# FFN combine moved from the vector engine to accumulating matmuls with diagonal weights; attention shift and root split by chunk

A Trainium2 kernel in raw Bass, reviewed for correctness before it was run.

## The reference

~~~python
import numpy as np
import jax
import jax.numpy as jnp
def _softmax(x, axis=-1):
    return jax.nn.softmax(x, axis=axis)
def _gelu(x):
    return jax.nn.gelu(x, approximate=True)
def _silu(x):
    return jax.nn.silu(x)
def _sigmoid(x):
    return jax.nn.sigmoid(x)
def _layernorm(x, axis=-1, eps=1e-05):
    m = jnp.mean(x, axis=axis, keepdims=True)
    v = jnp.var(x, axis=axis, keepdims=True)
    return (x - m) / jnp.sqrt(v + eps)
def _scatter_add(tgt, idx, src, axis=0):
    return tgt.at[idx].add(src)
def _segment_sum(src, seg, n):
    return jax.ops.segment_sum(src, seg, n)
kernel_name = 'mk_macaron_d1_jaxref_r8_f735e7'
def setup_inputs(seed: int=0):
    np.random.seed(seed)
    _w = jnp.asarray
    def _L0_attn_setup():
        import jax, jax.numpy as jnp
        import numpy as np
        D_MODEL = 128
        N_HEADS = 16
        D_HEAD = D_MODEL // N_HEADS
        EPS = 1e-06
        B, N = (1, 256)
        def _phi(x):
            return jax.nn.elu(x) + 1.0
        def _split_heads(y, b, n):
            return y.reshape(b, n, N_HEADS, D_HEAD).transpose(0, 2, 1, 3)
        key = jax.random.key(seed)
        ks = jax.random.split(key, 10)
        s = 1.0 / np.sqrt(D_MODEL)
        return {'x': jax.random.normal(ks[0], (B, N, D_MODEL), dtype=jnp.float32), 'mask': jnp.tril(jnp.ones((N, N), dtype=bool)), 'Wq': jax.random.normal(ks[1], (D_MODEL, D_MODEL), dtype=jnp.float32) * s, 'bq': jax.random.normal(ks[2], (D_MODEL,), dtype=jnp.float32) * s, 'Wk': jax.random.normal(ks[3], (D_MODEL, D_MODEL), dtype=jnp.float32) * s, 'bk': jax.random.normal(ks[4], (D_MODEL,), dtype=jnp.float32) * s, 'Wv': jax.random.normal(ks[5], (D_MODEL, D_MODEL), dtype=jnp.float32) * s, 'bv': jax.random.normal(ks[6], (D_MODEL,), dtype=jnp.float32) * s, 'Wo': jax.random.normal(ks[7], (D_MODEL, D_MODEL), dtype=jnp.float32) * s, 'bo': jax.random.normal(ks[8], (D_MODEL,), dtype=jnp.float32) * s}
    _L0_attn_in = _L0_attn_setup()
    def _L0_ffn_setup():
        import jax, jax.numpy as jnp
        import numpy as np
        NUM_EXPERTS = 8
        TOP_K = 2
        B, S, D, DF = (4, 256, 128, 512)
        key = jax.random.key(seed)
        ks = jax.random.split(key, 5)
        scale_in = 1.0 / np.sqrt(D)
        scale_ff = 1.0 / np.sqrt(DF)
        return {'x': jax.random.normal(ks[0], (B, S, D), dtype=jnp.float32), 'Wg': jax.random.normal(ks[1], (D, NUM_EXPERTS), dtype=jnp.float32) * scale_in, 'W1': jax.random.normal(ks[2], (NUM_EXPERTS, D, DF), dtype=jnp.float32) * scale_in, 'b1': jnp.zeros((NUM_EXPERTS, DF), dtype=jnp.float32), 'W2': jax.random.normal(ks[3], (NUM_EXPERTS, DF, D), dtype=jnp.float32) * scale_ff, 'b2': jnp.zeros((NUM_EXPERTS, D), dtype=jnp.float32)}
    _L0_ffn_in = _L0_ffn_setup()
    _d = {'L0_attn_x': _L0_attn_in['x'], 'L0_attn_mask': _L0_attn_in['mask'], 'L0_attn_Wq': _L0_attn_in['Wq'], 'L0_attn_bq': _L0_attn_in['bq'], 'L0_attn_Wk': _L0_attn_in['Wk'], 'L0_attn_bk': _L0_attn_in['bk'], 'L0_attn_Wv': _L0_attn_in['Wv'], 'L0_attn_bv': _L0_attn_in['bv'], 'L0_attn_Wo': _L0_attn_in['Wo'], 'L0_attn_bo': _L0_attn_in['bo'], 'L0_ffn_Wg': _L0_ffn_in['Wg'], 'L0_ffn_W1': _L0_ffn_in['W1'], 'L0_ffn_b1': _L0_ffn_in['b1'], 'L0_ffn_W2': _L0_ffn_in['W2'], 'L0_ffn_b2': _L0_ffn_in['b2']}
    _x0 = _d['L0_attn_x']
    _d['L0_attn_x'] = jax.random.normal(jax.random.fold_in(jax.random.key(seed), 1), (1, 2048, 128), dtype=_x0.dtype)
    del _x0
    return _d
def reference(L0_attn_x, L0_attn_mask, L0_attn_Wq, L0_attn_bq, L0_attn_Wk, L0_attn_bk, L0_attn_Wv, L0_attn_bv, L0_attn_Wo, L0_attn_bo, L0_ffn_Wg, L0_ffn_W1, L0_ffn_b1, L0_ffn_W2, L0_ffn_b2):
    def _L0_attn_ref(x, mask, Wq, bq, Wk, bk, Wv, bv, Wo, bo):
        import jax, jax.numpy as jnp
        import numpy as np
        D_MODEL = 128
        N_HEADS = 16
        D_HEAD = D_MODEL // N_HEADS
        EPS = 1e-06
        B, N = (1, 256)
        def _phi(x):
            return jax.nn.elu(x) + 1.0
        def _split_heads(y, b, n):
            return y.reshape(b, n, N_HEADS, D_HEAD).transpose(0, 2, 1, 3)
        b, n, _ = x.shape
        q = _phi(_split_heads(x @ Wq.T + bq, b, n))
        k = _phi(_split_heads(x @ Wk.T + bk, b, n))
        v = _split_heads(x @ Wv.T + bv, b, n)
        kv = jnp.einsum('bhnd,bhne->bhnde', k, v)
        kv_prefix = jnp.cumsum(kv, axis=2)
        k_prefix = jnp.cumsum(k, axis=2)
        numer = jnp.einsum('bhnd,bhnde->bhne', q, kv_prefix)
        denom = jnp.einsum('bhnd,bhnd->bhn', q, k_prefix)[..., None]
        out_heads = numer / (denom + EPS)
        merged = out_heads.transpose(0, 2, 1, 3).reshape(b, n, D_MODEL)
        return merged @ Wo.T + bo
    def _L0_ffn_ref(x, Wg, W1, b1, W2, b2):
        import jax, jax.numpy as jnp
        import numpy as np
        NUM_EXPERTS = 8
        TOP_K = 2
        B, S, D, DF = (4, 256, 128, 512)
        gate_logits = jnp.einsum('bsd,de->bse', x, Wg)
        top_w, top_i = jax.lax.top_k(gate_logits, TOP_K)
        top_w = jax.nn.softmax(top_w.astype(jnp.float32), axis=-1).astype(x.dtype)
        onehot = jax.nn.one_hot(top_i, NUM_EXPERTS, dtype=x.dtype)
        w_per_expert = jnp.einsum('bske,bsk->bse', onehot, top_w)
        results = jnp.zeros_like(x)
        for i in range(NUM_EXPERTS):
            h = jax.nn.gelu(jnp.einsum('bsd,df->bsf', x, W1[i]) + b1[i])
            out_i = jnp.einsum('bsf,fd->bsd', h, W2[i]) + b2[i]
            results = results + w_per_expert[..., i:i + 1] * out_i
        return results
    x = L0_attn_x
    x = x + 0.5 * _L0_ffn_ref(_layernorm(x, axis=-1), L0_ffn_Wg, L0_ffn_W1, L0_ffn_b1, L0_ffn_W2, L0_ffn_b2)
    x = x + _L0_attn_ref(_layernorm(x, axis=-1), L0_attn_mask, L0_attn_Wq, L0_attn_bq, L0_attn_Wk, L0_attn_bk, L0_attn_Wv, L0_attn_bv, L0_attn_Wo, L0_attn_bo)
    x = x + 0.5 * _L0_ffn_ref(_layernorm(x, axis=-1), L0_ffn_Wg, L0_ffn_W1, L0_ffn_b1, L0_ffn_W2, L0_ffn_b2)
    return x
_drawn_inputs = setup_inputs
def setup_inputs(seed=0):
    import zlib
    import numpy as np
    out = dict(_drawn_inputs(seed))
    spreads = {'L0_ffn_b1': (0.0, 0.1), 'L0_ffn_b2': (0.0, 0.1)}
    factors = {'L0_attn_bq': 22.089, 'L0_attn_bk': 26.072, 'L0_attn_Wq': 3.116}
    for name, (base, spread) in spreads.items():
        noise = np.random.default_rng([zlib.crc32(name.encode()), seed]).standard_normal(out[name].shape)
        drawn = base * np.exp(spread * noise) if base else spread * noise
        out[name] = jnp.asarray(drawn.astype(out[name].dtype))
    for name, factor in factors.items():
        out[name] = (out[name] * factor).astype(out[name].dtype)
    return out
~~~

## The kernel before

This version passed the check below.

Parts that the change does not touch are left out, as marked.

~~~python
from contextlib import ExitStack
import concourse.bass as bass
from concourse import mybir
F32 = mybir.dt.float32
F32R = mybir.dt.float32r
BF16 = mybir.dt.bfloat16
I32 = mybir.dt.int32
U32 = mybir.dt.uint32
ALU = mybir.AluOpType
ACT = mybir.ActivationFunctionType
AX = mybir.AxisListType
P = 128
RING = 3
def at_least(eng, sem, value):
    if isinstance(value, int) and value <= 0:
        return
    eng.wait_ge(sem, value)
def macaron_kernel(nc, x_d, Wa, ba, Wg, W1b, W2, b2, out_d):
    T, D = x_d.shape[1], x_d.shape[2]
    E, DF = W2.shape[0], W2.shape[1]
    H, DH = 16, D // 16
    NT = T // P
    FC = DF // P
    TOPK = 2
    NS = (TOPK * T + E * (P - 1)) // P
    QD = 3 * D
    VE = DH + 1
    LN_EPS, ATT_EPS = 1e-5, 1e-6
    CH = 4
    WARM_COUNTS, WARM_HOTS, WARM_INVERSE, WARM_EXPERTS, WARM_ATTENTION, WARM_PROJECT = 8, 4, 4, 8, 9, 4
    NC = NT // CH
    KT = TOPK * NT
    HOTS = ((0, 8), (8, 16), (16, 20))
    ACT_Q, POOL_Q = 20, 30
    assert D == P and NS % RING == 0 and T & (T - 1) == 0
    with ExitStack() as ctx:
        def sb(name, shape, dt=F32):
            return ctx.enter_context(nc.sbuf_tensor(name, shape, dt))
        def sem(name):
            return ctx.enter_context(nc.semaphore(name))
        banks = ctx.enter_context(nc.psum_tensor("banks", [P, 8, 512], F32))
# ... lines 42 to 125 left out
        gap_exp = sb("gap_exp", [P, NT])
        gap_den = sb("gap_den", [P, NT])
        half_w = sb("half_w", [P, TOPK, NT])
        xg = sb("xg", [P, RING, P])
        xgT = sb("xgT", [P, RING, P])
        h_pre = sb("h_pre", [P, RING, DF])
        h_act = sb("h_act", [P, RING, DF])
        y_tile = sb("y_tile", [P, RING, P])
        y_back = sb("y_back", [P, TOPK, NT, P])
        xa = sb("xa", [P, 2, P])
        xaT = sb("xaT", [P, 2, P])
        neg = sb("neg", [P, 2, 2 * P])
        expo = sb("expo", [P, 2, 2 * P])
        qk = sb("qk", [P, 2, 2 * P])
        vx = sb("vx", [P, 2, VE, H])
        qT = sb("qT", [P, 2, P])
        kv = sb("kv", [P, 2, DH, P])
        state = sb("state", [P, H * VE])
        state_raw = sb("state_raw", [P, H * VE])
# ... lines 145 to 150 left out
        mT = sb("mT", [P, 2, P])
        xn_rows = [nc.dram_tensor(f"xn_rows{f}", [T, D], F32).ap() for f in range(2)]
        y_rows = [nc.dram_tensor(f"y_rows{f}", [TOPK * T + NS * P, D], F32).ap() for f in range(2)]
        x_in = [sem(f"x_in{c}") for c in range(NC)]
        wg_in, w2_in, b2_in, attn_in = map(sem, ("wg_in", "w2_in", "b2_in", "attn_in"))
        w1b_in = [sem(f"w1b_in{r}") for r in range(RING)]
        experts_ready, expert_w_ready = sem("experts_ready"), sem("expert_w_ready")
        b2_blk_ready, w_all_ready, w_allT_ps, w_allT_sb = map(
            sem, ("b2_blk_ready", "w_all_ready", "w_allT_ps", "w_allT_sb"))
        b2_ps, b2_added, x_mid = sem("b2_ps"), sem("b2_added"), sem("x_mid")
        const_step, consts, blank_ready = sem("const_step"), sem("consts"), sem("blank_ready")
        center_ready, fold_ps, fold_sb, bo_added = map(sem, ("center_ready", "fold_ps", "fold_sb", "bo_added"))
        shift_step = sem("shift_step")
        dve_step = sem("dve_step")
        var_ready, std_ready, shift_ready = sem("var_ready"), sem("std_ready"), sem("shift_ready")
        xn_ready, xn_stored = sem("xn_ready"), sem("xn_stored")
        xnT_ps, xnT_sb, logits_ps = sem("xnT_ps"), sem("xnT_sb"), sem("logits_ps")
        chosen_ready, counts_ps, before_ps = sem("chosen_ready"), sem("counts_ps"), sem("before_ps")
        stats_ready = sem("stats_ready")
        att_var, att_rstd, ln3_root, ln3_step, ln3_ready = map(
            sem, ("att_var", "att_rstd", "ln3_root", "ln3_step", "ln3_ready"))
        hi_ready, pair_ready = sem("hi_ready"), sem("pair_ready")
        x_first, inter_ps = sem("x_first"), sem("inter_ps")
        hot_ready, back_ps, table_ready = sem("hot_ready"), sem("back_ps"), sem("table_ready")
        lo_ready, off_ready, act_hot_ready = sem("lo_ready"), sem("off_ready"), sem("act_hot_ready")
        gap_ready, gap_exp_ready = sem("gap_ready"), sem("gap_exp_ready")
        gathered = [sem(f"gathered{r}") for r in range(RING)]
        scattered = [sem(f"scattered{r}") for r in range(RING)]
        xg_ps, xg_sb, h_ps, h_biased, h_gelu = map(sem, ("xg_ps", "xg_sb", "h_ps", "h_biased", "h_gelu"))
        y_ps, y_sb = map(sem, ("y_ps", "y_sb"))
        y_loaded = [[sem(f"y_loaded{k}_{c}") for c in range(NC)] for k in range(TOPK)]
        xa_sb, xa_ps, xaT_sb, qkv_ps = map(sem, ("xa_sb", "xa_ps", "xaT_sb", "qkv_ps"))
# ... lines 183 to 185 left out
        prod_sb, local_sb, nd_sb, den_sb, rden_sb = map(sem, ("prod_sb", "local_sb", "nd_sb", "den_sb", "rden_sb"))
        merged_sb, m_ps, mT_sb, proj_ps, x_attn = map(sem, ("merged_sb", "m_ps", "mT_sb", "proj_ps", "x_attn"))
        x_final, out_stored = sem("x_final"), sem("out_stored")
        spare_ready = sem("spare_ready")
        xg_bank = banks[:, 0, 0:P]
        def y_bank(r): return banks[:, 5 + r, 0:P]
        def h_bank(r): return banks[:, 2 + r, :]
        w_allT_bank = banks[:, 1, 0:P]
        def xnT_bank(c): return banks[:, 2 + c, :]
        PARTS = (((0, NT // 2), (NT // 2, NT)), ((0, NT - 2), (NT - 2, NT)))
        def logit_bank(f, k):
            bank, first = (((6, 0), (0, 0)), ((3, H * VE), (0, 0)))[f][k]
            return banks[:, bank, first:first + NT * E]
        def parts_done(f, k):
            return len(PARTS[0]) * f + k + 1
        before_bank = banks[:, 7, 0:NT * E]
        count_bank = banks[:, 1, 0:E]
        back_bank = banks[:, 0, 0:2 * NS]
        prefix_bank = banks[:, 0:3, 0:VE // 3 * P]
        qkv_bank = banks[:, 4, 0:QD]
        xa_bank, qT_bank, xn_bank = banks[:, 5, 0:P], banks[:, 5, P:2 * P], banks[:, 4, QD:QD + P]
        def xn_tail_bank(t): return banks[:, (1, 2, 4, 5)[t % 4], 0:P]
        inter_bank = banks[:, 3, 0:H * VE]
        proj_bank, m_bank = banks[:, 6, 0:P], banks[:, 6, P:2 * P]
# ... lines 210 to 220 left out
        def _(sp):
# ... lines 222 to 231 left out
            for f in range(2):
                if f == 0:
                    rows = xn_rows[0].rearrange("(t p) d -> p t d", p=P)
                    for c in range(NC):
                        sp.wait_ge(xn_ready, CH * (c + 1))
                        sp.dma_start(rows[:, c * CH:(c + 1) * CH, :], xn[:, c * CH:(c + 1) * CH, :]).then_inc(xn_stored, 16)
                else:
                    rows = xn_rows[1].rearrange("(t p) d -> p t d", p=P)
                    for c in range(NC):
                        sp.wait_ge(xn_ready, NT + CH * (c + 1))
                        sp.dma_start(rows[:, c * CH:(c + 1) * CH, :], xn[:, c * CH:(c + 1) * CH, :]).then_inc(xn_stored, 16)
                sp.wait_ge(experts_ready, f + 1)
                base = NS * f
                def stage(i, r):
                    e = sp.value_load(expert_i[0:1, bass.ds(i, 1)], min_val=0, max_val=E - 1)
                    at_least(sp, h_ps, base + i - RING + 1)
                    at_least(sp, h_biased, base + i - RING + 1)
                    sp.dma_start(w1b[:, r, :], W1b[bass.ds(e, 1), :, :].rearrange("a p n -> (a p) n")).then_inc(w1b_in[r], 16)
                slots(sp, stage)
                for r in range(RING):
                    sp.wait_ge(scattered[r], 16 * (NS // RING) * (f + 1))
                back_rows = y_rows[f][0:TOPK * T, :].rearrange("(k t p) d -> k p t d", k=TOPK, p=P)
                for c in range(NC):
                    for k in range(TOPK):
                        sp.dma_start(y_back[:, k, c * CH:(c + 1) * CH, :],
                                     back_rows[k, :, c * CH:(c + 1) * CH, :]).then_inc(y_loaded[k][c], 16)
            out_v = out_d[0].rearrange("(t p) d -> p t d", p=P)
            for c in range(NC):
                sp.wait_ge(x_final, CH * (c + 1))
                sp.dma_start(out_v[:, c * CH:(c + 1) * CH, :], x[:, c * CH:(c + 1) * CH, :]).then_inc(out_stored, 16)
            sp.wait_ge(out_stored, 16 * NC)
        @block.gpsimd
        def _(pool):
            g = nc.gpsimd
            g.memset(ident[:, :], 0.0).then_inc(const_step, 1)
            g.memset(tri[:, :], 1.0).then_inc(const_step, 1)
            g.memset(strict_bf[:, :], 1.0).then_inc(const_step, 1)
            g.memset(before[:, :, :], 1.0).then_inc(const_step, 1)
            g.memset(head_mask[:, :, :], 1.0).then_inc(const_step, 1)
            pool.wait_ge(const_step, 5)
            g.affine_select(out=ident[:, :], in_=ident[:, :], compare_op=ALU.not_equal, fill=1.0, base=0,
                            pattern=[[-1, P]], channel_multiplier=1).then_inc(consts, 1)
# ... lines 274 to 282 left out
            g.iota(full_tiles[:, :], pattern=[[P, NT]], base=0, channel_multiplier=0, **flt).then_inc(consts, 1)
            g.iota(pair_no[:, :], pattern=[[1, TOPK * NT]], base=1, channel_multiplier=0, **flt).then_inc(consts, 1)
            g.iota(own_lane[:, :], pattern=[[0, 1]], base=0, channel_multiplier=1, **flt).then_inc(consts, 1)
            g.affine_select(out=tri[:, :], in_=tri[:, :], compare_op=ALU.is_ge, fill=0.0, base=0,
# ... lines 287 to 314 left out
            def ffn_moves(f):
                for a in range(0, KT, KT // 4):
                    pool.wait_ge(hi_ready, 2 * f + 2 * a // KT + 1)
                    b = a + KT // 4
                    g.tensor_tensor(hi_val[:, a:b, 1, :], hi_hot[:, a:b, :],
                                    pair_no[:, a:b].unsqueeze(2).to_broadcast([P, KT // 4, NS]), ALU.mult).then_inc(pair_ready, 1)
                for q in range(POOL_Q, KT):
                    g.tensor_scalar(lo_hot[:, q, :], lane_no[:, :], lo_f[:, q:q + 1], None,
                                    ALU.is_equal).then_inc(pair_ready, 1)
                pool.wait_ge(xn_stored, 16 * NC * (f + 1))
                pool.wait_ge(table_ready, f + 1)
                lag = 7
                for n in range(NS + lag):
# ... lines 328 to 332 left out
                        ).then_inc(gathered[n % RING], 16)
                    i = n - lag
                    if i >= 0:
                        pool.wait_ge(y_sb, NS * f + i + 1)
                        g.indirect_dma_start(
                            out=y_rows[f][:, :],
                            out_offset=bass.IndirectOffsetOnAxis(ap=dst_row[:, i:i + 1], axis=0),
                            in_=y_tile[:, i % RING, :], in_offset=None,
                        ).then_inc(scattered[i % RING], 16)
            def reciprocal_root(k, a, b):
                pool.wait_ge(att_var, k + 1)
                g.tensor_tensor(rstd[:, a:b], var[:, a:b], minus_half[:, a:b], ALU.pow).then_inc(att_rstd, 1)
            ffn_moves(0)
            reciprocal_root(0, 0, CH)
            def outer(i):
                r = i % 2
                pool.wait_ge(phi_sb, i + 1)
                pool.wait_ge(v_sb, i + 1)
                at_least(pool, prefix_ps, i - 1)
                k4 = qk[:, r, P:2 * P].rearrange("p (h d) -> p h d", h=H).unsqueeze(1).to_broadcast([P, DH, H, DH])
                v4 = vx[:, r, 0:DH, :].unsqueeze(3).to_broadcast([P, DH, H, DH])
                o4 = kv[:, r, :, :].rearrange("p e (h d) -> p e h d", h=H)
                g.tensor_tensor(o4, k4, v4, ALU.mult).then_inc(kv_sb, 1)
            def ln3_moments(b):
                t = b * CH
                pool.wait_ge(stats_ready, NT + t + CH)
                at_least(pool, ln3_ready, b)
                st = stats[:, t:t + CH, :]
                g.tensor_tensor(halves_3[:, :, :], st[:, :, 1:3], st[:, :, 4:6], ALU.add).then_inc(ln3_step, 1)
                g.tensor_tensor(apart_3[:, :], st[:, :, 1], st[:, :, 4], ALU.subtract).then_inc(ln3_step, 1)
                pool.wait_ge(ln3_step, b * 7 + 2)
                g.tensor_tensor(halves_3[:, :, :], halves_3[:, :, :], halves_scale[:, :, :], ALU.mult).then_inc(ln3_step, 1)
                g.tensor_tensor(apart_quarter_3[:, :], apart_3[:, :], quarter[:, :], ALU.mult).then_inc(ln3_step, 1)
                pool.wait_ge(ln3_step, b * 7 + 4)
                g.tensor_tensor(apart_3[:, :], apart_3[:, :], apart_quarter_3[:, :], ALU.mult).then_inc(ln3_step, 1)
                g.tensor_tensor(var_3[:, :], halves_3[:, :, 1], eps[:, :], ALU.add).then_inc(ln3_step, 1)
                pool.wait_ge(ln3_step, b * 7 + 6)
                g.tensor_tensor(var_3[:, :], var_3[:, :], apart_3[:, :], ALU.add).then_inc(ln3_step, 1)
            def ln3_roots(b):
                t = b * CH
                pool.wait_ge(ln3_step, b * 7 + 7)
                g.tensor_tensor(rstd_3[:, t:t + CH], var_3[:, :], minus_half[:, 0:CH], ALU.pow).then_inc(ln3_root, 1)
                pool.wait_ge(ln3_root, b + 1)
                g.tensor_tensor(shift_3[:, t:t + CH], halves_3[:, :, 0], rstd_3[:, t:t + CH], ALU.mult).then_inc(ln3_ready, 1)
            def add_bo(j):
                pool.wait_ge(xa_sb, 2 * j + 2)
                x2 = x[:, 2 * j:2 * j + 2, :]
                g.tensor_tensor(x2, x2, w_fold[:, QD:].unsqueeze(1).to_broadcast([P, 2, P]), ALU.add).then_inc(bo_added, 1)
            def own_heads(i):
                pool.wait_ge(raw_sb, i + 1)
                pool.wait_ge(inter_ps, i + 1)
                g.tensor_tensor(state[:, :], state_raw[:, :], head_mask[:, :, :].rearrange("p e h -> p (e h)"),
                                ALU.mult).then_inc(state_sb, 1)
            for i in range(NT):
                outer(i)
                if i == 0:
                    reciprocal_root(1, CH, NT)
                    pool.wait_ge(fold_sb, 2)
                if i % 2 == 0:
                    add_bo(i // 2)
                if i > CH and i % CH == 3:
                    ln3_moments(i // CH - 1)
                if i > 2 * CH and i % CH == 1:
                    ln3_roots(i // CH - 2)
                if 0 < i:
                    own_heads(i - 1)
# ... lines 399 to 403 left out
        def _(act):
            s = nc.scalar
            def ffn(f):
# ... lines 407 to 414 left out
                if f == 0:
                    act.wait_ge(fold_ps, 1)
                    s.copy(wg_mid[:, :], banks[:, 1, 0:E]).then_inc(fold_sb, 1)
                    s.copy(w_fold[:, :], banks[:, 7, :]).then_inc(fold_sb, 1)
                act.wait_ge(lo_ready, f + 1)
                for q in range(ACT_Q, POOL_Q):
# ... lines 421 to 427 left out
                act.wait_ge(gap_ready, f + 1)
                s.activation(gap_exp[:, :], gap[:, :], ACT.Exp).then_inc(gap_exp_ready, 1)
                s.activation(warm[:, f, 1:2], tri[:, 0:1], ACT.Gelu_apprx_tanh)
                base = NS * f
                def rows(i, r):
                    act.wait_ge(xg_ps, base + i + 1)
                    at_least(act, h_ps, base + i - RING + 1)
                    s.copy(xgT[:, r, :], xg_bank).then_inc(xg_sb, 1)
                def step(i, r, lead=True):
                    if lead:
                        rows(i + 2, (r + 2) % RING)
                    act.wait_ge(h_biased, base + i + 1)
                    at_least(act, y_ps, base + i - RING + 1)
                    s.activation(h_act[:, r, :], h_pre[:, r, :], ACT.Gelu_apprx_tanh).then_inc(h_gelu, 1)
                rows(0, 0)
                rows(1, 1)
                for r in range(RING):
                    step(r, r)
                with act.Fori(1, NS // RING - 1) as j:
                    for r in range(RING):
                        step(j * RING + r, r)
                for r in range(RING):
                    step(NS - RING + r, r, lead=(r + 2 < RING))
                if f == 0:
                    s.activation(warm[:, f, 2:3], tri[:, 0:1], ACT.Exp)
                act.wait_ge(w_allT_ps, f + 1)
                s.copy(w_allT[:, :], w_allT_bank).then_inc(w_allT_sb, 1)
            ffn(0)
            def norm_3(t):
                act.wait_ge(ln3_ready, t // CH + 1)
                s.activation(xn[:, t, :], x[:, t, :], ACT.Identity,
                             bias=shift_3[:, t:t + 1], scale=rstd_3[:, t:t + 1]).then_inc(xn_ready, 1)
            def turned_3(t, bank):
                act.wait_ge(xnT_ps, NC + t + 1)
                s.copy(xnT[:, (t % 2) * P:(t % 2 + 1) * P], bank).then_inc(xnT_sb, 1)
            def norm(i):
                if i == CH:
                    act.wait_ge(shift_ready, 2)
                at_least(act, xa_ps, i - 1)
                s.activation(xa[:, i % 2, :], x[:, i, :], ACT.Identity,
                             bias=shift[:, i:i + 1], scale=rstd[:, i:i + 1]).then_inc(xa_sb, 1)
            def pre(i):
                r = i % 2
                act.wait_ge(xa_ps, i + 1)
                at_least(act, qkv_ps, i - 1)
                s.copy(xaT[:, r, :], xa_bank).then_inc(xaT_sb, 1)
                act.wait_ge(qkv_ps, i + 1)
                at_least(act, exp_sb, i - 1)
                s.activation(neg[:, r, :], qkv_bank[:, 0:2 * P], ACT.Relu, scale=-1.0).then_inc(neg_sb, 1)
                at_least(act, kv_sb, i - 1)
                at_least(act, state_ps, i - 1)
                s.copy(vx[:, r, 0:DH, :], qkv_bank[:, 2 * P:QD].rearrange("p (h d) -> p d h", h=H)).then_inc(v_sb, 1)
                if i >= 4:
                    turned_3(i - 4, xn_bank)
                act.wait_ge(neg_sb, i + 1)
                at_least(act, phi_sb, i - 1)
                s.activation(expo[:, r, :], neg[:, r, :], ACT.Exp, scale=-1.0).then_inc(exp_sb, 1)
            def post(i):
                act.wait_ge(m_ps, i + 1)
                at_least(act, proj_ps, i - 1)
                s.copy(mT[:, i % 2, :], m_bank).then_inc(mT_sb, 1)
            act.wait_ge(consts, 14)
            act.wait_ge(shift_ready, 1)
            norm(0)
            norm(1)
            pre(0)
            pre(1)
            norm(2)
            NORM_LAG = 2 * CH + 3
            for i in range(NT):
                act.wait_ge(qT_ps, i + 1)
                at_least(act, inter_ps, i - 1)
# ... lines 500 to 521 left out
        def _(dve):
            v = nc.vector
            steps = [0]
            def link(ins):
                steps[0] += 1
                ins.then_inc(dve_step, 1)
                dve.wait_ge(dve_step, steps[0])
            def variance(a, b, done):
                me, mo = stats[:, a:b, 1], stats[:, a:b, 4]
                v.tensor_tensor(m_sum[:, a:b], me, mo, ALU.add).then_inc(dve_step, 1)
                v.tensor_tensor(v_sum[:, a:b], stats[:, a:b, 2], stats[:, a:b, 5], ALU.add).then_inc(dve_step, 1)
                steps[0] += 2
                link(v.tensor_tensor(m_dif[:, a:b], me, mo, ALU.subtract))
                v.tensor_scalar(mean[:, a:b], m_sum[:, a:b], 0.5, None, ALU.mult).then_inc(dve_step, 1)
                steps[0] += 1
                link(v.scalar_tensor_tensor(out=v_dif[:, a:b], in0=m_dif[:, a:b], scalar=0.25, in1=m_dif[:, a:b],
                                            op0=ALU.mult, op1=ALU.mult))
                link(v.scalar_tensor_tensor(out=v_dif[:, a:b], in0=v_sum[:, a:b], scalar=1.0 / D, in1=v_dif[:, a:b],
                                            op0=ALU.mult, op1=ALU.add))
                v.tensor_scalar(var[:, a:b], v_dif[:, a:b], LN_EPS, None, ALU.add).then_inc(done, 1)
            def attention_shift(k, a, b):
                dve.wait_ge(att_rstd, k + 1)
                v.scalar_tensor_tensor(out=shift[:, a:b], in0=mean[:, a:b], scalar=-1.0, in1=rstd[:, a:b],
                                       op0=ALU.mult, op1=ALU.mult).then_inc(shift_step, 1)
                dve.wait_ge(shift_step, k + 1)
                v.tensor_scalar(shift[:, a:b], shift[:, a:b], 1.0, None, ALU.add).then_inc(shift_ready, 1)
            def gate_and_route(f):
                if f == 0:
                    dve.wait_ge(consts, 14)
                for k, (a, b) in enumerate(PARTS[f]):
# ... lines 552 to 615 left out
                v.scalar_tensor_tensor(out=empty[:, :], in0=back[:, NS:2 * NS], scalar=0.0, in1=spare_row[:, :],
                                       op0=ALU.is_equal, op1=ALU.mult).then_inc(dve_step, 1)
                steps[0] += 1
                link(v.scalar_tensor_tensor(out=row_f[:, :], in0=back[:, NS:2 * NS], scalar=float(P), in1=back[:, 0:NS],
# ... lines 620 to 622 left out
                v.tensor_scalar(src_row[:, :], dst_row[:, :], T - 1, None, ALU.bitwise_and).then_inc(table_ready, 1)
                v.tensor_scalar(expert_w[:, :], expert_f[:, :], float(E - 1), float(DF), ALU.min, ALU.mult).then_inc(expert_w_ready, 1)
                both = logit[:, :, :].unsqueeze(1).to_broadcast([P, TOPK, NT, E])
                link(v.tensor_tensor(picked[:, :, :, :], is_rank[:, :, :, :], both, ALU.mult))
                link(v.tensor_reduce(top[:, :, :], picked[:, :, :, :], AX.X, ALU.add))
                if f == 0:
                    v.tensor_tensor(gap[:, :], top[:, 1, :], top[:, 0, :], ALU.subtract).then_inc(gap_ready, 1)
                else:
                    link(v.tensor_tensor(gap[:, :], top[:, 1, :], top[:, 0, :], ALU.subtract))
                    dve.wait_ge(ln3_ready, NC)
                    v.tensor_tensor(gap[:, :], gap[:, :], rstd_3[:, :], ALU.mult).then_inc(gap_ready, 1)
                dve.wait_ge(gap_exp_ready, f + 1)
                link(v.tensor_scalar(gap_den[:, :], gap_exp[:, :], 1.0, 2.0, ALU.add, ALU.mult))
                link(v.reciprocal(half_w[:, 0, :], gap_den[:, :]))
                link(v.tensor_tensor(half_w[:, 1, :], half_w[:, 0, :], gap_exp[:, :], ALU.mult))
                link(v.tensor_tensor(w_pair[:, :, :, :], is_rank[:, :, :, :],
                                     half_w[:, :, :].unsqueeze(3).to_broadcast([P, TOPK, NT, E]), ALU.mult))
                v.tensor_tensor(w_all[:, :, :], w_pair[:, 0, :, :], w_pair[:, 1, :, :], ALU.add).then_inc(w_all_ready, 1)
            def experts(f):
                base = NS * f
                def hidden(i, r):
                    dve.wait_ge(h_ps, base + i + 1)
                    at_least(dve, h_gelu, base + i - RING + 1)
                    v.tensor_tensor(h_pre[:, r, :].rearrange("p (c n) -> p c n", c=FC),
                                    h_bank(r).rearrange("p (c n) -> p c n", c=FC),
                                    w1b[:, r, DF:DF + FC].unsqueeze(2).to_broadcast([P, FC, P]),
                                    ALU.add).then_inc(h_biased, 1)
                def output(j, r):
                    i = j * RING + r
                    dve.wait_ge(y_ps, base + i + 1)
                    at_least(dve, scattered[r], j * 16 + 16 * (NS // RING) * f)
                    v.tensor_copy(y_tile[:, r, :], y_bank(r)).then_inc(y_sb, 1)
                LAG = 2
                hidden(0, 0)
# ... lines 657 to 664 left out
                output(NS // RING - 1, RING - 1)
            def phi(i):
                dve.wait_ge(exp_sb, i + 1)
                at_least(dve, local_sb, i - 1)
                at_least(dve, kv_sb, i - 1)
                at_least(dve, state_ps, i - 1)
                v.scalar_tensor_tensor(out=qk[:, i % 2, :], in0=qkv_bank[:, 0:2 * P], scalar=0.0, in1=expo[:, i % 2, :],
                                       op0=ALU.max, op1=ALU.add).then_inc(phi_sb, 1)
            def combine(f):
                for c in range(NC):
                    dve.wait_ge(b2_ps, NC * f + c + 1)
                    xc = x[:, c * CH:(c + 1) * CH, :].rearrange("p t d -> p (t d)")
                    v.tensor_tensor(xc, banks[:, 2 + c, :], xc, ALU.add).then_inc(b2_added, 1)
                for t in range(NT):
                    if t % CH == 0:
                        dve.wait_ge(y_loaded[0][t // CH], 16 * (f + 1))
                        dve.wait_ge(b2_added, NC * f + t // CH + 1)
                        for u in range(t, t + CH):
                            v.scalar_tensor_tensor(out=x[:, u, :], in0=y_back[:, 0, u, :],
                                                   scalar=half_w[:, 0, u:u + 1], in1=x[:, u, :],
                                                   op0=ALU.mult, op1=ALU.add).then_inc(x_first, 1)
                        dve.wait_ge(y_loaded[1][t // CH], 16 * (f + 1))
                    dve.wait_ge(x_first, NT * f + t + 1)
                    v.scalar_tensor_tensor(out=x[:, t, :], in0=y_back[:, 1, t, :],
                                           scalar=half_w[:, 1, t:t + 1], in1=x[:, t, :],
                                           op0=ALU.mult, op1=ALU.add).then_inc(x_final if f else x_mid, 1)
                    if f == 0 and t:
                        dve.wait_ge(x_mid, t)
                        v.bn_stats(stats[:, t - 1, :], x[:, t - 1, :]).then_inc(stats_ready, 1)
                        if t == CH:
                            dve.wait_ge(stats_ready, CH)
                            variance(0, CH, att_var)
                    if f == 0 and t == NT - 3:
                        phi(0)
                    if f == 0 and t == 2 * CH - 2:
                        attention_shift(0, 0, CH)
                if f == 0:
                    dve.wait_ge(x_mid, NT)
                    v.bn_stats(stats[:, NT - 1, :], x[:, NT - 1, :]).then_inc(stats_ready, 1)
                    dve.wait_ge(stats_ready, NT)
                    variance(CH, NT, att_var)
            v.memset(blank[:, :], 0.0).then_inc(blank_ready, 1)
            def start_half(half):
                a, b = half * NT // 2, (half + 1) * NT // 2
                for t in range(a, b):
                    if t % CH == 0:
                        dve.wait_ge(x_in[t // CH], 16)
                    v.bn_stats(stats[:, t, :], x[:, t, :]).then_inc(dve_step, 1)
                steps[0] += b - a
                dve.wait_ge(dve_step, steps[0])
                variance(a, b, var_ready)
                dve.wait_ge(std_ready, half + 1)
                link(v.reciprocal(rstd[:, a:b], std[:, a:b]))
                for t in range(a, b):
                    v.tensor_scalar(xn[:, t, :], x[:, t, :], mean[:, t:t + 1], rstd[:, t:t + 1],
                                    ALU.subtract, ALU.mult).then_inc(xn_ready, 1)
            start_half(0)
            start_half(1)
# ... lines 723 to 725 left out
            def attend(i):
# ... lines 727 to 730 left out
                v.tensor_tensor(prod[:, :].rearrange("p (b e n) -> p b e n", b=3, n=P),
                                prefix_bank.rearrange("p b (e n) -> p b e n", n=P), q4, ALU.mult).then_inc(prod_sb, 1)
                dve.wait_ge(prod_sb, i + 1)
                at_least(dve, nd_sb, i)
                v.tensor_reduce(local[:, :, :].rearrange("p e h -> p (e h)"),
                                prod[:, :].rearrange("p (g d) -> p g d", d=DH), AX.X, ALU.add).then_inc(local_sb, 1)
                dve.wait_ge(local_sb, i + 1)
                dve.wait_ge(inter_ps, i + 1)
                v.tensor_tensor(nd[:, :, :].rearrange("p e h -> p (e h)"), inter_bank,
                                local[:, :, :].rearrange("p e h -> p (e h)"), ALU.add).then_inc(nd_sb, 1)
                if i:
                    residual(i - 1)
                dve.wait_ge(nd_sb, i + 1)
                v.tensor_scalar(den[:, :], nd[:, DH, :], ATT_EPS, None, ALU.add).then_inc(den_sb, 1)
                dve.wait_ge(den_sb, i + 1)
                v.reciprocal(rden[:, :], den[:, :]).then_inc(rden_sb, 1)
                if i:
                    moments(i - 1)
                dve.wait_ge(rden_sb, i + 1)
                at_least(dve, m_ps, i - 1)
                v.tensor_tensor(merged[:, r, :].rearrange("p (h d) -> p d h", h=H), nd[:, 0:DH, :],
                                rden[:, :].unsqueeze(1).to_broadcast([P, DH, H]), ALU.mult).then_inc(merged_sb, 1)
                if i == 0:
                    attention_shift(1, CH, NT)
            def residual(i):
                dve.wait_ge(bo_added, i // 2 + 1)
                dve.wait_ge(proj_ps, i + 1)
                v.tensor_tensor(x[:, i, :], proj_bank, x[:, i, :], ALU.add).then_inc(x_attn, 1)
            def moments(i):
                dve.wait_ge(x_attn, i + 1)
                v.bn_stats(stats[:, i, :], x[:, i, :]).then_inc(stats_ready, 1)
            for i in range(NT):
                if i + 1 < NT:
# ... lines 764 to 769 left out
        def _(pe):
            mm = nc.tensor.matmul
            def keep_warm(n, bank=6):
                for _ in range(n):
                    mm(banks[:, bank, :], blank[:, 0:P], blank[:, :], start=True, stop=True)
# ... lines 775 to 835 left out
            def experts(f):
# ... lines 837 to 861 left out
                def transposed_rows(j, r, ahead):
# ... lines 863 to 866 left out
                    pe.transpose(xg_bank, xg[:, slot_r, :], ident[:, :]).then_inc(xg_ps, 1)
                def step(j, r, last=False):
                    i = j * RING + r
                    if not (last and r + 2 >= RING):
# ... lines 871 to 882 left out
                        step(j, r)
                for r in range(RING):
                    step(NS // RING - 1, r, last=True)
                output(NS - 1, (NS - 1) % RING)
                if f == 0:
                    pe.wait_ge(b2_blk_ready, 1)
                pe.wait_ge(w_all_ready, f + 1)
                pe.transpose(w_allT_bank, w_all[:, :, :].rearrange("p t e -> p (t e)"), ident[:, :]).then_inc(w_allT_ps, 1)
                pe.wait_ge(w_allT_sb, f + 1)
                pe.wait_ge(y_sb, NS * (f + 1))
                for c in range(NC):
                    last = mm(banks[:, 2 + c, :], w_allT[:, :],
                              b2_blk[:, c * CH:(c + 1) * CH, :].rearrange("p t n -> p (t n)"), start=True, stop=True)
                    last.then_inc(b2_ps, 1)
            gate()
            route(0)
            experts(0)
            wqkv = w_fold[:, 0:QD]
            def turn_3(t, bank):
                pe.wait_ge(x_attn, t + 1)
                at_least(pe, xnT_sb, NC + t)
                pe.transpose(bank, x[:, t, :], ident[:, :]).then_inc(xnT_ps, 1)
            def gate_3(t, part=0, done=False):
                pe.wait_ge(xnT_sb, NC + t + 1)
                last = mm(logit_bank(1, part)[:, t * E:(t + 1) * E], xnT[:, (t % 2) * P:(t % 2 + 1) * P], wg_mid[:, :],
                          start=True, stop=True)
                if done:
                    last.then_inc(logits_ps, 1)
            def turn_x(i):
                pe.wait_ge(xa_sb, i + 1)
                at_least(pe, xaT_sb, i)
                at_least(pe, qT_sb, i - 1)
                pe.transpose(xa_bank, xa[:, i % 2, :], ident[:, :]).then_inc(xa_ps, 1)
            def project(i):
                at_least(pe, phi_sb, i)
# ... lines 918 to 984 left out
_INS = ['L0_attn_x', 'W_attn', 'b_attn', 'L0_ffn_Wg', 'W1b', 'L0_ffn_W2', 'L0_ffn_b2']
def kernel(**inputs):
# ... lines 987 to 992 left out
    E, D, DF = W1.shape
# ... lines 994 to 997 left out
    for name in _INS:
        a = _np.ascontiguousarray(inputs[name])
        arrays[f"in_{name}"] = a
        args.append(nc.dram_tensor(f"in_{name}", a.shape, _mybir.dt.from_np(a.dtype), kind="ExternalInput").ap())
    shape = inputs['L0_attn_x'].shape
    out = nc.dram_tensor("out_0", shape, _mybir.dt.float32, kind="ExternalOutput").ap()
# ... lines 1004 to 1007 left out
~~~

## The change

Both FFN passes end by adding to `x` the two expert outputs of each token, weighted by `half_w`, plus the b2 term. The change gives that sum to TensorE. ScalarE builds diagonal matrices from `ident` and `half_w` between its GELU steps, and the PE accumulates the b2 product and the diagonal products into one PSUM bank per chunk, so VectorE needs only one add per chunk. Warm-up matmuls fill the PE's wait for the rows loaded into `y_back`, and the attention's reciprocal root and shift are computed chunk by chunk to shorten the start of attention.

~~~diff
--- before.py
+++ after.py
@@ -26,9 +26,9 @@
     QD = 3 * D
     VE = DH + 1
     LN_EPS, ATT_EPS = 1e-5, 1e-6
     CH = 4
-    WARM_COUNTS, WARM_HOTS, WARM_INVERSE, WARM_EXPERTS, WARM_ATTENTION, WARM_PROJECT = 8, 4, 4, 8, 9, 4
+    WARM_COUNTS, WARM_HOTS, WARM_INVERSE, WARM_EXPERTS, WARM_COMBINE, WARM_ATTENTION, WARM_PROJECT = 8, 4, 4, 8, 16, 9, 4
     NC = NT // CH
     KT = TOPK * NT
     HOTS = ((0, 8), (8, 16), (16, 20))
     ACT_Q, POOL_Q = 20, 30
@@ -131,8 +131,9 @@
         h_pre = sb("h_pre", [P, RING, DF])
         h_act = sb("h_act", [P, RING, DF])
         y_tile = sb("y_tile", [P, RING, P])
         y_back = sb("y_back", [P, TOPK, NT, P])
+        diag = sb("diag", [P, NT, TOPK, P])
         xa = sb("xa", [P, 2, P])
         xaT = sb("xaT", [P, 2, P])
         neg = sb("neg", [P, 2, 2 * P])
         expo = sb("expo", [P, 2, 2 * P])
@@ -156,9 +157,9 @@
         w1b_in = [sem(f"w1b_in{r}") for r in range(RING)]
         experts_ready, expert_w_ready = sem("experts_ready"), sem("expert_w_ready")
         b2_blk_ready, w_all_ready, w_allT_ps, w_allT_sb = map(
             sem, ("b2_blk_ready", "w_all_ready", "w_allT_ps", "w_allT_sb"))
-        b2_ps, b2_added, x_mid = sem("b2_ps"), sem("b2_added"), sem("x_mid")
+        half_ready, diag_ready, mix_ps, x_mid = map(sem, ("half_ready", "diag_ready", "mix_ps", "x_mid"))
         const_step, consts, blank_ready = sem("const_step"), sem("consts"), sem("blank_ready")
         center_ready, fold_ps, fold_sb, bo_added = map(sem, ("center_ready", "fold_ps", "fold_sb", "bo_added"))
         shift_step = sem("shift_step")
         dve_step = sem("dve_step")
@@ -169,9 +170,9 @@
         stats_ready = sem("stats_ready")
         att_var, att_rstd, ln3_root, ln3_step, ln3_ready = map(
             sem, ("att_var", "att_rstd", "ln3_root", "ln3_step", "ln3_ready"))
         hi_ready, pair_ready = sem("hi_ready"), sem("pair_ready")
-        x_first, inter_ps = sem("x_first"), sem("inter_ps")
+        inter_ps = sem("inter_ps")
         hot_ready, back_ps, table_ready = sem("hot_ready"), sem("back_ps"), sem("table_ready")
         lo_ready, off_ready, act_hot_ready = sem("lo_ready"), sem("off_ready"), sem("act_hot_ready")
         gap_ready, gap_exp_ready = sem("gap_ready"), sem("gap_exp_ready")
         gathered = [sem(f"gathered{r}") for r in range(RING)]
@@ -191,8 +192,9 @@
         def y_bank(r): return banks[:, 5 + r, 0:P]
         def h_bank(r): return banks[:, 2 + r, :]
         w_allT_bank = banks[:, 1, 0:P]
         def xnT_bank(c): return banks[:, 2 + c, :]
+        def mix_bank(c): return banks[:, (2, 3, 0, 1)[c], :]
         PARTS = (((0, NT // 2), (NT // 2, NT)), ((0, NT - 2), (NT - 2, NT)))
         def logit_bank(f, k):
             bank, first = (((6, 0), (0, 0)), ((3, H * VE), (0, 0)))[f][k]
             return banks[:, bank, first:first + NT * E]
@@ -256,9 +258,9 @@
                         sp.dma_start(y_back[:, k, c * CH:(c + 1) * CH, :],
                                      back_rows[k, :, c * CH:(c + 1) * CH, :]).then_inc(y_loaded[k][c], 16)
             out_v = out_d[0].rearrange("(t p) d -> p t d", p=P)
             for c in range(NC):
-                sp.wait_ge(x_final, CH * (c + 1))
+                sp.wait_ge(x_final, c + 1)
                 sp.dma_start(out_v[:, c * CH:(c + 1) * CH, :], x[:, c * CH:(c + 1) * CH, :]).then_inc(out_stored, 16)
             sp.wait_ge(out_stored, 16 * NC)
         @block.gpsimd
         def _(pool):
@@ -338,13 +340,14 @@
                             out=y_rows[f][:, :],
                             out_offset=bass.IndirectOffsetOnAxis(ap=dst_row[:, i:i + 1], axis=0),
                             in_=y_tile[:, i % RING, :], in_offset=None,
                         ).then_inc(scattered[i % RING], 16)
-            def reciprocal_root(k, a, b):
-                pool.wait_ge(att_var, k + 1)
+            def reciprocal_root(k):
+                a, b = k * CH, (k + 1) * CH
+                pool.wait_ge(att_var, min(k, 1) + 1)
                 g.tensor_tensor(rstd[:, a:b], var[:, a:b], minus_half[:, a:b], ALU.pow).then_inc(att_rstd, 1)
             ffn_moves(0)
-            reciprocal_root(0, 0, CH)
+            reciprocal_root(0)
             def outer(i):
                 r = i % 2
                 pool.wait_ge(phi_sb, i + 1)
                 pool.wait_ge(v_sb, i + 1)
@@ -384,10 +387,11 @@
                 g.tensor_tensor(state[:, :], state_raw[:, :], head_mask[:, :, :].rearrange("p e h -> p (e h)"),
                                 ALU.mult).then_inc(state_sb, 1)
             for i in range(NT):
                 outer(i)
+                if i + 1 < NC:
+                    reciprocal_root(i + 1)
                 if i == 0:
-                    reciprocal_root(1, CH, NT)
                     pool.wait_ge(fold_sb, 2)
                 if i % 2 == 0:
                     add_bo(i // 2)
                 if i > CH and i % CH == 3:
@@ -438,13 +442,23 @@
                         rows(i + 2, (r + 2) % RING)
                     act.wait_ge(h_biased, base + i + 1)
                     at_least(act, y_ps, base + i - RING + 1)
                     s.activation(h_act[:, r, :], h_pre[:, r, :], ACT.Gelu_apprx_tanh).then_inc(h_gelu, 1)
+                def weights(t):
+                    for k in range(TOPK):
+                        s.activation(diag[:, t, k, :], ident[:, :], ACT.Copy,
+                                     scale=half_w[:, k, t:t + 1]).then_inc(diag_ready, 1)
                 rows(0, 0)
                 rows(1, 1)
                 for r in range(RING):
                     step(r, r)
-                with act.Fori(1, NS // RING - 1) as j:
+                act.wait_ge(half_ready, f + 1)
+                for t in range(NT):
+                    step(RING + t, t % RING)
+                    weights(t)
+                for i in range(RING + NT, 2 * RING + NT - 1):
+                    step(i, i % RING)
+                with act.Fori((2 * RING + NT - 1) // RING, NS // RING - 1) as j:
                     for r in range(RING):
                         step(j * RING + r, r)
                 for r in range(RING):
                     step(NS - RING + r, r, lead=(r + 2 < RING))
@@ -460,10 +474,10 @@
             def turned_3(t, bank):
                 act.wait_ge(xnT_ps, NC + t + 1)
                 s.copy(xnT[:, (t % 2) * P:(t % 2 + 1) * P], bank).then_inc(xnT_sb, 1)
             def norm(i):
-                if i == CH:
-                    act.wait_ge(shift_ready, 2)
+                if i % CH == 0:
+                    act.wait_ge(shift_ready, i // CH + 1)
                 at_least(act, xa_ps, i - 1)
                 s.activation(xa[:, i % 2, :], x[:, i, :], ACT.Identity,
                              bias=shift[:, i:i + 1], scale=rstd[:, i:i + 1]).then_inc(xa_sb, 1)
             def pre(i):
@@ -486,9 +500,8 @@
                 act.wait_ge(m_ps, i + 1)
                 at_least(act, proj_ps, i - 1)
                 s.copy(mT[:, i % 2, :], m_bank).then_inc(mT_sb, 1)
             act.wait_ge(consts, 14)
-            act.wait_ge(shift_ready, 1)
             norm(0)
             norm(1)
             pre(0)
             pre(1)
@@ -538,9 +551,10 @@
                                             op0=ALU.mult, op1=ALU.mult))
                 link(v.scalar_tensor_tensor(out=v_dif[:, a:b], in0=v_sum[:, a:b], scalar=1.0 / D, in1=v_dif[:, a:b],
                                             op0=ALU.mult, op1=ALU.add))
                 v.tensor_scalar(var[:, a:b], v_dif[:, a:b], LN_EPS, None, ALU.add).then_inc(done, 1)
-            def attention_shift(k, a, b):
+            def attention_shift(k):
+                a, b = k * CH, (k + 1) * CH
                 dve.wait_ge(att_rstd, k + 1)
                 v.scalar_tensor_tensor(out=shift[:, a:b], in0=mean[:, a:b], scalar=-1.0, in1=rstd[:, a:b],
                                        op0=ALU.mult, op1=ALU.mult).then_inc(shift_step, 1)
                 dve.wait_ge(shift_step, k + 1)
@@ -633,9 +647,10 @@
                     v.tensor_tensor(gap[:, :], gap[:, :], rstd_3[:, :], ALU.mult).then_inc(gap_ready, 1)
                 dve.wait_ge(gap_exp_ready, f + 1)
                 link(v.tensor_scalar(gap_den[:, :], gap_exp[:, :], 1.0, 2.0, ALU.add, ALU.mult))
                 link(v.reciprocal(half_w[:, 0, :], gap_den[:, :]))
-                link(v.tensor_tensor(half_w[:, 1, :], half_w[:, 0, :], gap_exp[:, :], ALU.mult))
+                v.tensor_tensor(half_w[:, 1, :], half_w[:, 0, :], gap_exp[:, :], ALU.mult).then_inc(half_ready, 1)
+                dve.wait_ge(half_ready, f + 1)
                 link(v.tensor_tensor(w_pair[:, :, :, :], is_rank[:, :, :, :],
                                      half_w[:, :, :].unsqueeze(3).to_broadcast([P, TOPK, NT, E]), ALU.mult))
                 v.tensor_tensor(w_all[:, :, :], w_pair[:, 0, :, :], w_pair[:, 1, :, :], ALU.add).then_inc(w_all_ready, 1)
             def experts(f):
@@ -671,39 +686,24 @@
                 v.scalar_tensor_tensor(out=qk[:, i % 2, :], in0=qkv_bank[:, 0:2 * P], scalar=0.0, in1=expo[:, i % 2, :],
                                        op0=ALU.max, op1=ALU.add).then_inc(phi_sb, 1)
             def combine(f):
                 for c in range(NC):
-                    dve.wait_ge(b2_ps, NC * f + c + 1)
+                    dve.wait_ge(mix_ps, NC * f + c + 1)
                     xc = x[:, c * CH:(c + 1) * CH, :].rearrange("p t d -> p (t d)")
-                    v.tensor_tensor(xc, banks[:, 2 + c, :], xc, ALU.add).then_inc(b2_added, 1)
-                for t in range(NT):
-                    if t % CH == 0:
-                        dve.wait_ge(y_loaded[0][t // CH], 16 * (f + 1))
-                        dve.wait_ge(b2_added, NC * f + t // CH + 1)
-                        for u in range(t, t + CH):
-                            v.scalar_tensor_tensor(out=x[:, u, :], in0=y_back[:, 0, u, :],
-                                                   scalar=half_w[:, 0, u:u + 1], in1=x[:, u, :],
-                                                   op0=ALU.mult, op1=ALU.add).then_inc(x_first, 1)
-                        dve.wait_ge(y_loaded[1][t // CH], 16 * (f + 1))
-                    dve.wait_ge(x_first, NT * f + t + 1)
-                    v.scalar_tensor_tensor(out=x[:, t, :], in0=y_back[:, 1, t, :],
-                                           scalar=half_w[:, 1, t:t + 1], in1=x[:, t, :],
-                                           op0=ALU.mult, op1=ALU.add).then_inc(x_final if f else x_mid, 1)
-                    if f == 0 and t:
-                        dve.wait_ge(x_mid, t)
-                        v.bn_stats(stats[:, t - 1, :], x[:, t - 1, :]).then_inc(stats_ready, 1)
-                        if t == CH:
+                    v.tensor_tensor(xc, mix_bank(c), xc, ALU.add).then_inc(x_final if f else x_mid, 1)
+                    if f == 0:
+                        dve.wait_ge(x_mid, c + 1)
+                        for t in range(c * CH, (c + 1) * CH):
+                            v.bn_stats(stats[:, t, :], x[:, t, :]).then_inc(stats_ready, 1)
+                        if c == 0:
                             dve.wait_ge(stats_ready, CH)
                             variance(0, CH, att_var)
-                    if f == 0 and t == NT - 3:
-                        phi(0)
-                    if f == 0 and t == 2 * CH - 2:
-                        attention_shift(0, 0, CH)
+                        if c == 1:
+                            attention_shift(0)
                 if f == 0:
-                    dve.wait_ge(x_mid, NT)
-                    v.bn_stats(stats[:, NT - 1, :], x[:, NT - 1, :]).then_inc(stats_ready, 1)
                     dve.wait_ge(stats_ready, NT)
                     variance(CH, NT, att_var)
+                    phi(0)
             v.memset(blank[:, :], 0.0).then_inc(blank_ready, 1)
             def start_half(half):
                 a, b = half * NT // 2, (half + 1) * NT // 2
                 for t in range(a, b):
@@ -749,10 +749,10 @@
                 dve.wait_ge(rden_sb, i + 1)
                 at_least(dve, m_ps, i - 1)
                 v.tensor_tensor(merged[:, r, :].rearrange("p (h d) -> p d h", h=H), nd[:, 0:DH, :],
                                 rden[:, :].unsqueeze(1).to_broadcast([P, DH, H]), ALU.mult).then_inc(merged_sb, 1)
-                if i == 0:
-                    attention_shift(1, CH, NT)
+                if i + 1 < NC:
+                    attention_shift(i + 1)
             def residual(i):
                 dve.wait_ge(bo_added, i // 2 + 1)
                 dve.wait_ge(proj_ps, i + 1)
                 v.tensor_tensor(x[:, i, :], proj_bank, x[:, i, :], ALU.add).then_inc(x_attn, 1)
@@ -888,13 +888,20 @@
                     pe.wait_ge(b2_blk_ready, 1)
                 pe.wait_ge(w_all_ready, f + 1)
                 pe.transpose(w_allT_bank, w_all[:, :, :].rearrange("p t e -> p (t e)"), ident[:, :]).then_inc(w_allT_ps, 1)
                 pe.wait_ge(w_allT_sb, f + 1)
-                pe.wait_ge(y_sb, NS * (f + 1))
                 for c in range(NC):
-                    last = mm(banks[:, 2 + c, :], w_allT[:, :],
-                              b2_blk[:, c * CH:(c + 1) * CH, :].rearrange("p t n -> p (t n)"), start=True, stop=True)
-                    last.then_inc(b2_ps, 1)
+                    mm(mix_bank(c), w_allT[:, :], b2_blk[:, c * CH:(c + 1) * CH, :].rearrange("p t n -> p (t n)"),
+                       start=True, stop=False, skip_group_check=True)
+                keep_warm(WARM_COMBINE)
+                pe.wait_ge(diag_ready, TOPK * NT * (f + 1))
+                for c in range(NC):
+                    for k in range(TOPK):
+                        pe.wait_ge(y_loaded[k][c], 16 * (f + 1))
+                        for t in range(c * CH, (c + 1) * CH):
+                            last = mm(mix_bank(c)[:, (t % CH) * P:(t % CH + 1) * P], diag[:, t, k, :], y_back[:, k, t, :],
+                                      start=False, stop=(k == TOPK - 1), skip_group_check=True)
+                    last.then_inc(mix_ps, 1)
             gate()
             route(0)
             experts(0)
             wqkv = w_fold[:, 0:QD]
~~~

## The check

The check is the build for the chip, then a run in the instruction-level simulator with its race detector on. The run must end, and the outputs must be finite and agree with the reference within bounds. The ways it can end:

A. it passes
B. a data race: two accesses to the same memory (SBUF, PSUM or DRAM) that nothing orders, a PSUM bank conflict among them
C. a semaphore race: a wait that different increments can meet, or an increment or clear that is not ordered with a wait and can change what the wait sees
D. deadlock or hang: instructions wait on each other for ever, whether the build finds the cycle, the simulator stops, or the run times out
E. NaN or inf turns up in an output or on the way
F. wrong values: finite, but they differ from the reference by more than the check allows
G. a read of memory that was never written or still holds another tile's data, or an access out of bounds
H. the build refuses the kernel: no space, an operand or instruction that the hardware rules do not allow, or a check of the builder such as low-precision accumulation
I. the chip stops the program with an error

## The review, before the run

Sizes: T=2048, so NT=16 and NC=4. NS=(4096+1016)//128=39, giving 13 trips of RING=3.

**PSUM at the end of `experts(f)`, the riskiest place.** The old code held the PE with `pe.wait_ge(y_sb, NS * (f + 1))` before its b2 matmuls, which reached bank 5, that is `y_bank(0)`. The new `mix_bank` uses banks 2, 3, 0 and 1, none of them a y bank, and the wait is gone. The new `keep_warm(WARM_COMBINE)` has no bank argument, so `def keep_warm(n, bank=6)` writes all 512 columns of bank 6. `y_bank(r)` is `banks[:, 5 + r, 0:P]`, so bank 6 is `y_bank(1)`.

The last user of `y_bank(1)` is i=37 (37 % 3 = 1). VectorE reads it in `v.tensor_copy(y_tile[:, r, :], y_bank(r)).then_inc(y_sb, 1)`. Ordering needs the PE to know y_sb >= NS*f+38. What the PE knows:
- A ring of three y banks requires y_sb >= 36 before output 38. The PE's output body is not shown, but reuse asks for no more.
- `w_all_ready` is raised in `gate_and_route`, before VectorE enters its `experts`.
- `w_allT_sb` comes from ScalarE, which waits on `w_allT_ps`, `h_biased` and `y_ps`. The last `h_biased` is hidden(38), which with `LAG = 2` should precede output 37 on VectorE.
- `diag_ready` and `y_loaded` would help (`y_loaded` follows all scatters, hence all of y_sb), but both are waited for after the warm-up matmuls.

So nothing orders VectorE's read of bank 6 at i=37 before the warm-up write, in either pass. In practice the copy probably finishes first, because a transpose, a ScalarE copy and four 512-column matmuls lie between. A happens-before race detector does not count that. The Trainium skill's page "PSUM — Partial Sum Buffer" also makes a TensorE write and a VectorE read of one bank and quadrant a collision, which needs a semaphore.

**Other mix banks.** Banks 2 and 3: hidden's reads reach the PE through `h_biased` and `h_gelu`. Bank 0: the last `xg_bank` copy precedes the `w_allT` copy on ScalarE. Bank 1: its copy raises `w_allT_sb`. Attention rewrites banks 0 to 3 only after `phi(0)`, now after all combine reads. Safe.

**Accumulation.** The b2 matmul starts each whole bank; later ones use `start=False` on 128-column parts. The warm-up clears bits in bank 6 only. Transposing a diagonal changes nothing, so out[m] = half_w[m]*y[m]. Correct.

**`diag` and `half_w`.** There are 32 increments per pass against `TOPK * NT * (f + 1)`. Slice 0 of `half_w` is linked before slice 1 raises `half_ready`. ScalarE sees `ident` through VectorE's `consts` wait. Second-pass rewrites are ordered through attention and `gap_exp_ready`.

**ScalarE loop.** Steps 0–2, 3–18, 19–20, then `Fori` 7..11 (21–35), then 36–38: each slot once, with matching ring index. `half_ready` precedes VectorE's `experts`, so no cycle.

**Counts.** `mix_ps`, `x_final` and `x_mid` rise four times per use. `att_rstd` and `shift_ready` rise four times; root k waits for `att_var` 1, then 2. Shift 1 still comes at the end of `attend(0)`, and norm(4) waits for it. No deadlock found.

**`y_back`.** Second-pass loads follow `xn_ready`, which descends from `proj_ps`, after the PE's reads. Safe.

**Space and operands.** `diag` adds 16 KiB per partition; a rough sum leaves room. Three semaphores replace three. The per-partition scale on `ACT.Copy` looks legal.

The least trust belongs to `keep_warm(WARM_COMBINE)` together with the dropped `y_sb` wait.

Chances: A 14%, B 75%, C 2%, D 2%, E 1%, F 2%, G 1%, H 2%, I 1%.
Forecast: B.

## The result

The version failed with a data race.

~~~text
PsumBankConflict: PSUM bank conflict (core 0): PE WRITE(banks) and the earlier DVE READ(banks) both use PSUM bank 6, partitions 0-31, and nothing orders them: the earlier instruction is DVE instruction #200 and engine PE is only synchronized with DVE instructions through #198. Two engines may not access one 2048-byte PSUM bank within the same 32-partition quadrant at the same time, reads included and whether or not their bytes overlap (here partitions 0-127 on DVE and 0-127 on PE): the bank is one single-ported RAM per partition and the hardware does not arbitrate. On trn2 the NEFF runs to completion and NRT reports TRAINIUM_NC_ERROR_TYPE_PSUM_COLLISION (NRT_EXEC_COMPLETED_WITH_ERR, code 1004), a colliding read can return corrupted data and a colliding Activation or DVE write is mostly dropped; measured for every pairing of a PE write, an Activation read or write and a DVE read or write in one block, clean across quadrants and across banks. Order the two with a semaphore wait, or put them on different banks. (neuron-cc's scheduler fences such pairs, in a pass concourse does not run; Tile serializes the accesses to each PSUM bank.)
Prior Instruction I-2494 : DVE TensorCopy wait:S[scattered1]>=192 out=[dt.float32@y_tile_set+128:[[384, 128], [1, 128]]] in=[dt.float32@banks_set+3072:[[4096, 128], [1, 128]]]  update:S[y_sb]++1
Current Instruction I-3801 :  PE Matmult out=[dt.float32@banks_set+3072:[[4096, 128], [1, 512]]] in=[dt.bfloat16@blank_set:[[512, 128], [1, 512]], dt.bfloat16@blank_set:[[512, 128], [1, 128]]] start_tensor_calc=True stop_tensor_calc=True tile_size=(128, 128) tile_position=(0, 0) 
~~~

## The repair

A later version passed the same check. Against the failing version:

~~~diff
--- before.py
+++ after.py
@@ -886,19 +886,19 @@
                 output(NS - 1, (NS - 1) % RING)
                 if f == 0:
                     pe.wait_ge(b2_blk_ready, 1)
                 pe.wait_ge(w_all_ready, f + 1)
                 pe.transpose(w_allT_bank, w_all[:, :, :].rearrange("p t e -> p (t e)"), ident[:, :]).then_inc(w_allT_ps, 1)
                 pe.wait_ge(w_allT_sb, f + 1)
                 for c in range(NC):
                     mm(mix_bank(c), w_allT[:, :], b2_blk[:, c * CH:(c + 1) * CH, :].rearrange("p t n -> p (t n)"),
                        start=True, stop=False, skip_group_check=True)
-                keep_warm(WARM_COMBINE)
+                keep_warm(WARM_COMBINE, bank=4)
                 pe.wait_ge(diag_ready, TOPK * NT * (f + 1))
                 for c in range(NC):
                     for k in range(TOPK):
                         pe.wait_ge(y_loaded[k][c], 16 * (f + 1))
                         for t in range(c * CH, (c + 1) * CH):
                             last = mm(mix_bank(c)[:, (t % CH) * P:(t % CH + 1) * P], diag[:, t, k, :], y_back[:, k, t, :],
                                       start=False, stop=(k == TOPK - 1), skip_group_check=True)
                     last.then_inc(mix_ps, 1)
             gate()
~~~

## Why

The fault lies in two edits to the tail of the PE's `experts(f)`, taken together. The old code had `pe.wait_ge(y_sb, NS * (f + 1))` ahead of the b2 matmuls. The new code drops that wait and adds `keep_warm(WARM_COMBINE)`. That call gives no bank, so `def keep_warm(n, bank=6)` sends `mm(banks[:, bank, :], blank[:, 0:P], blank[:, :], start=True, stop=True)` to bank 6. Bank 6 is also `y_bank(1)`, by `def y_bank(r): return banks[:, 5 + r, 0:P]`.

The tool's message fits this exactly. Both instructions address `banks` at element 3072, which is 6 × 512. The earlier one is `v.tensor_copy(y_tile[:, r, :], y_bank(r)).then_inc(y_sb, 1)`, waiting for `scattered1` to reach 192. The code's value is `j * 16 + 16 * (NS // RING) * f`, and with f=0 and j=12 that is 192. With f=1 the value is never below 208. So this is the first pass, r=1, i = 12 × 3 + 1 = 37: the last use of `y_bank(1)` in the pass. The later instruction multiplies `blank` by `blank` over 512 columns, which is the body of `keep_warm`. Any `keep_warm` later in PE order would come after the `y_loaded` waits, which already imply every copy of the pass.

Nothing before the warm-up makes the PE wait for that copy:
- The mix banks are 2, 3, 0 and 1, so the four b2 matmuls need no y bank to be free.
- `w_all_ready` is raised in `gate_and_route`, before the copies.
- `w_allT_sb` comes from ScalarE. It proves the hidden adds through `h_biased`, but not this copy.
- The waits on `diag_ready` and `y_loaded` stand after the warm-up. `y_loaded` would prove the copy, because SP waits for all scatters and each scatter waits for `y_sb`.

The tool says that the PE is synchronized with DVE instructions through #198, and the copy is #200. With `LAG = 2`, the likely reading is hidden(38), output(36), output(37) as #198, #199, #200. The vector lines that would confirm it are left out.

The repair is one line, `keep_warm(WARM_COMBINE, bank=4)`. Bank 4 is `h_bank(2)`, whose last VectorE reader is hidden(38). ScalarE's last GELU waits for that `h_biased`, and the `w_allT` copy follows it on ScalarE. The PE waits for that copy's `w_allT_sb` before it warms up. So the write to bank 4 is really ordered: this is a cure, not a silenced check. The dropped `y_sb` wait stays dropped and the version passes, so that removal alone was sound for the mix banks. The diagonal weights, the accumulation flags, the `Fori` bounds and the chunked shift and root are unchanged in the passing version and had no part in the fault.

Restoring the `y_sb` wait ahead of the warm-up would also order the two accesses, at the price of starting the warm-up later (not run). The run stopped in the first pass. By the code, the second pass would have the same gap, but no run shows that. Nor does the evidence show whether the two accesses would overlap in time.

## On a chip

It could do harm if a warm-up matmul overlaps the copy in time or lands before it. If it lands before, the copy takes the zeros that `blank` times `blank` leaves in the bank. The skill's PSUM page says that a TensorE write and a VectorE read of one bank and quadrant raise `PSUM_COLLISION` (status 1004) and that the reader mostly gets wrong data, here wrong expert rows in `y_tile`. Whether the four mix matmuls and the transpose ahead of the warm-up leave enough time on a chip is shown by nothing here.

## The review in hindsight

The review forecast B and named the right place, the right bank and the right copy, i=37. The deciding step was resolving the default argument: "The new `keep_warm(WARM_COMBINE)` has no bank argument, so `def keep_warm(n, bank=6)` writes all 512 columns of bank 6. `y_bank(r)` is `banks[:, 5 + r, 0:P]`, so bank 6 is `y_bank(1)`."

It then asked what each PE wait proves about VectorE and noticed that `y_loaded`, which would order the copy, is waited for "after the warm-up matmuls". It also counted `diag_ready` as a help, which it is not: its increments belong to ScalarE's steps 3 to 18 and prove nothing about slot 37. The message's "only synchronized with DVE instructions through #198" agrees with its finding that hidden(38) is known to the PE and output 37 is not. Its trace of the mix banks, the ScalarE loop and the counts is consistent with a repair that changed only the bank.

The statement "In practice the copy probably finishes first" rests on no run, and it passes over the copy's own wait for `scattered1`, a DMA completion. It was offered as likely and did not change the forecast.

## What to carry to other kernels

When a wait is removed because its consumer moved to other banks, list every instruction that follows it on that engine, and check each one's banks against what the remaining waits prove. Dummy warm-up matmuls are real PSUM writes: resolve their default bank and find that bank's last reader or writer on another engine. A wait that stands after the write does not order it. Here, putting the dummy writes in a bank whose last reader was already proven finished cured the conflict without a new wait. Before choosing such a bank elsewhere, check also that it holds no data still needed and no open accumulation group, since `start=True` overwrites and clears the written-bits, and that its next user on another engine is ordered after the dummy writes.
